# A change to a kernel

A Trainium2 kernel in Tile. Each change is traced through the code before it is run; then its result is given, and at the end why.

## The inputs

The reference program's inputs, by name, type and shape:

~~~text
L0_attn_u: float32 [2, 1024, 128]
L0_attn_W_in: float32 [772, 128]
L0_attn_conv_w: float32 [512, 4]
L0_attn_conv_b: float32 [512]
L0_attn_dt_bias: float32 [4]
L0_attn_A_log: float32 [4]
L0_attn_D: float32 [4]
L0_attn_norm_weight: float32 [256]
L0_attn_W_out: float32 [128, 256]
L0_ffn_w1: float32 [8, 128, 64]
L0_ffn_b1: float32 [8, 64]
L0_ffn_w2: float32 [8, 64, 128]
L0_ffn_b2: float32 [8, 128]
L0_ffn_centroids: float32 [8, 128]
L0_ffn_w_route: float32 [8, 128]
L1_attn_Wq: float32 [128, 128]
L1_attn_Wk: float32 [128, 128]
L1_attn_Wv: float32 [128, 128]
L1_attn_Wb: float32 [128]
L1_attn_ln_g: float32 [128]
L1_attn_ln_b: float32 [128]
L1_ffn_router_w: float32 [8, 128]
L1_ffn_experts_bias: float32 [8]
L1_ffn_w1: float32 [8, 128, 256]
L1_ffn_w3: float32 [8, 128, 256]
L1_ffn_w2: float32 [8, 256, 128]
L1_ffn_sw1: float32 [1, 128, 256]
L1_ffn_sw3: float32 [1, 128, 256]
L1_ffn_sw2: float32 [1, 256, 128]
L2_attn_ln_g: float32 [128]
L2_attn_ln_b: float32 [128]
L2_attn_w_qkv: float32 [128, 384]
L2_attn_b_qkv: float32 [384]
L2_attn_w_gate: float32 [128, 128]
L2_attn_b_gate: float32 [128]
L2_attn_w_proj: float32 [128, 128]
L2_attn_b_proj: float32 [128]
L2_ffn_norm1_w: float32 [128]
L2_ffn_Wq: float32 [128, 128]
L2_ffn_Wk: float32 [128, 32]
L2_ffn_Wv: float32 [128, 32]
L2_ffn_Wo: float32 [128, 128]
L2_ffn_norm2_w: float32 [128]
L2_ffn_router_w: float32 [128, 8]
L2_ffn_router_b: float32 [8]
L2_ffn_W1: float32 [8, 128, 512]
L2_ffn_b1: float32 [8, 512]
L2_ffn_W2: float32 [8, 128, 512]
L2_ffn_b2: float32 [8, 512]
L2_ffn_W3: float32 [8, 512, 128]
L2_ffn_b3: float32 [8, 128]
L3_attn_norm_w: float32 [128]
L3_attn_op_w: float32 [128, 128]
L3_attn_op_b: float32 [128]
L3_attn_f_in_w: float32 [514, 64]
L3_attn_f_conv_w: float32 [384, 4]
L3_attn_f_conv_b: float32 [384]
L3_attn_f_dt_bias: float32 [2]
L3_attn_f_A_log: float32 [2]
L3_attn_f_D: float32 [2]
L3_attn_f_gnorm_w: float32 [128]
L3_attn_f_outp_w: float32 [64, 128]
L3_attn_b_in_w: float32 [514, 64]
L3_attn_b_conv_w: float32 [384, 4]
L3_attn_b_conv_b: float32 [384]
L3_attn_b_dt_bias: float32 [2]
L3_attn_b_A_log: float32 [2]
L3_attn_b_D: float32 [2]
L3_attn_b_gnorm_w: float32 [128]
L3_attn_b_outp_w: float32 [64, 128]
L3_ffn_router_w: float32 [16, 128]
L3_ffn_router_bias: float32 [16]
L3_ffn_up_proj: float32 [16, 128, 64]
L3_ffn_gate_proj: float32 [16, 128, 64]
L3_ffn_down_proj: float32 [16, 64, 128]
L3_ffn_sh_gate: float32 [128, 128]
L3_ffn_sh_up: float32 [128, 128]
L3_ffn_sh_down: float32 [128, 128]
~~~

## The kernel

This version passes the check below. Parts that the changes do not touch are left out, as marked.

~~~python
from contextlib import ExitStack
from itertools import chain
import numpy as np
import concourse.bacc as bacc
import concourse.bass as bass
import concourse.tile as tile
from concourse import mybir
from concourse.bass_utils import run_bass_kernel_spmd
F32 = mybir.dt.float32
F32R = mybir.dt.float32r
I32 = mybir.dt.int32
AF = mybir.ActivationFunctionType
ALU = mybir.AluOpType
AX = mybir.AxisListType
PSUM = bass.MemoryType.PSUM
DRAM = bass.MemoryType.DRAM
P = 128
NB, SEQ = 2, 1024
T = NB * SEQ
NT = T // P
TPB = SEQ // P
G = 4
NG = NT // G
LATE = [b * NG // NB + n for n in range(NG // NB) for b in range(NB)]
# ... lines 25 to 29 left out
    def __init__(self):
        self.parts, self.at, self.n = [], {}, 0
    def add(self, name, a):
        a = np.asarray(a)
        rows, dims = a.shape[0], a.shape[1:]
        flat = np.zeros((P, int(np.prod(dims))), np.float32)
        flat[:rows] = a.reshape(rows, -1)
        self.at[name] = (rows, self.n, dims)
# ... lines 38 to 40 left out
        return np.ascontiguousarray(np.concatenate(self.parts, axis=1))
class View:
    def __init__(self, t, pack):
        self.t, self.at = t, pack.at
    def __getitem__(self, name):
        rows, off, dims = self.at[name]
# ... lines 47 to 99 left out
    copy = np.arange(32) // 8
# ... lines 101 to 154 left out
    wq = np.asarray(i["L2_ffn_Wq"]).reshape(P, 4, 4, 1, 8).transpose(0, 2, 1, 3, 4)
    k.add("wq", np.repeat(wq, 4, axis=3).reshape(P, 4, P))
    wk = np.asarray(i["L2_ffn_Wk"]).reshape(P, 4, 1, 8)
# ... lines 158 to 165 left out
    parts = [
        a("W1"),
        a("W2"),
        a("W3").reshape(8, 4, P, P).transpose(0, 2, 1, 3).reshape(8, P, 512),
        a("b1").reshape(8, 4, P).transpose(0, 2, 1),
        a("b2").reshape(8, 4, P).transpose(0, 2, 1),
        np.broadcast_to(a("b3")[:, None, :], (8, P, P)),
    ]
    return np.concatenate(parts, axis=2)
# ... lines 175 to 199 left out
    nw = np.asarray(i["L3_attn_norm_w"])
# ... lines 201 to 214 left out
class Kern:
    def __init__(self, tc, c):
        self.tc, self.nc, self.c = tc, tc.nc, c
        self.turn = 0
        self.table, self.users, self.ahead = None, [], None
    def phase(self, name):
        table = self.nc.scalar.preload_act_table_set(name)
        for op in self.users or [self.table] * (self.table is not None):
            self.behind(table, op)
        self.table, self.users = table, []
    def act(self, out, in_, func, **kw):
        op = self.nc.scalar.activation(out, in_, func, **kw)
        if self.table is not None:
            self.behind(op, self.table)
        self.users.append(op)
        return op
# ... lines 231 to 236 left out
        w, a = (pool.tile(shape, F32, name="nw" + n, tag="nw" + n + str(shape[-1]), bufs=2) for n in "wa")
        yield lambda: nc.vector.tensor_scalar(w, in_, 0.5 * mul, 0.5 * eps, ALU.mult, ALU.add)
        yield from self.newton_rounds(out, w, a)
    def newton_rounds(self, out, w, a):
        nc = self.nc
        yield lambda: nc.vector.tensor_scalar(out.bitcast(I32), w.bitcast(I32), -0.5, 1593268703.0, ALU.mult, ALU.add)
        for _ in range(3):
            yield lambda: nc.vector.tensor_mul(a, out, out)
            yield lambda: nc.vector.scalar_tensor_tensor(a, a, -1.0, w, ALU.mult, ALU.mult)
            yield lambda: nc.vector.scalar_tensor_tensor(out, a, 1.5, out, ALU.add, ALU.mult)
    def copy(self, out, in_):
        self.turn += 1
        if self.turn % 2:
            self.nc.scalar.copy(out, in_)
        else:
            self.nc.vector.tensor_copy(out, in_)
    def mm(self, out, lhsT, rhs, start=True, stop=True):
        op = self.nc.tensor.matmul(out, lhsT=lhsT, rhs=rhs, start=start, stop=stop)
        if self.ahead is not None:
            self.behind(op, self.ahead)
        self.latest = op
    def to_feature_major(self, ps, src, dst, g):
        pt = ps.tile([P, G, P], F32, name="tp", tag="ps")
        for j in range(G):
            self.nc.tensor.transpose(pt[:, j, :], src(g * G + j), self.c["ident"])
        self.copy(dst[:, g * G * P : (g + 1) * G * P], pt.rearrange("p a b -> p (a b)"))
    def rsqrt(self, out, in_, mul, eps):
        nc = self.nc
        nc.vector.tensor_scalar(out, in_, mul, eps, ALU.mult, ALU.add)
        self.act(out, out, AF.Sqrt)
        nc.vector.reciprocal(out, out)
    def powers(self, out, in_, mul, eps):
        self.nc.vector.tensor_scalar(out, in_, mul, eps, ALU.mult, ALU.add)
        self.act(out, out, AF.Ln)
# ... lines 271 to 278 stand in the diff
            nc.vector.bn_aggr(mv[:, j, :], st)
        if newton:
            self.newton(pool, rs, mv[:, :, 1], 1.0, eps)
        else:
            self.rsqrt(rs, mv[:, :, 1], 1.0, eps)
        return mv, rs
    def mean_squares(self, out, mv, rs):
        self.nc.vector.tensor_mul(out, mv[:, :, 1], rs)
        self.nc.vector.tensor_mul(out, out, rs)
    def normalise(self, pool, ps, x, xn, xT, xs=None, ms=None):
        for g in range(NG):
            mv, rs = self.moments(pool, lambda j: x[:, g * G + j, :], G, 1e-5, "ln")
            if ms is not None:
                self.mean_squares(ms[:, g * G : (g + 1) * G], mv, rs)
            for j in range(G):
                i = g * G + j
                self.nc.vector.tensor_scalar(xn[:, i, :], x[:, i, :], mv[:, j, 0:1], rs[:, j : j + 1], ALU.subtract, ALU.mult)
            if xs is not None:
                keep_rows(self, xs, xn, g)
            self.to_feature_major(ps, lambda i: xn[:, i, :], xT, g)
# ... lines 299 to 302 left out
        before, e, after = self.softplus_parts(pool, out, x, shape)
# ... lines 304 to 308 left out
    def softplus_parts(self, pool, out, x, shape):
# ... lines 310 to 312 left out
        before = [lambda: v.scalar_tensor_tensor(e, x, -1.0, x, ALU.mult, ALU.min)]
        after = [
            lambda: v.tensor_scalar_add(s, e, 2.0),
            lambda: v.reciprocal(s, s),
            lambda: v.tensor_mul(s, s, e),
            lambda: v.tensor_mul(s2, s, s),
            lambda: v.tensor_scalar_mul(q, s2, 1.0 / 17.0),
# ... lines 320 to 325 left out
    def top2(self, pool, lg, E, both=None):
        nc = self.nc
        n_tiles = lg.shape[1]
        big = [P, n_tiles, E]
# ... lines 330 to 349 left out
    def lead(self, pool, m1, m2, first):
        d = pool.tile([P, NT], F32, name="rd", tag="rd")
        self.behind(self.nc.vector.tensor_sub(d, m2, m1), first)
        return d
    def pair_softmax(self, pool, d):
        nc = self.nc
        w = pool.tile([P, NT], F32, name="rw", tag="rw")
        self.act(d, d, AF.Exp)
        nc.vector.tensor_scalar_add(w, d, 1.0)
        nc.vector.reciprocal(w, w)
        nc.vector.tensor_mul(d, d, w)
        return w, d
# ... lines 362 to 371 left out
        lg = pool.tile([P, NT, E], F32, name="lg", tag="lg")
# ... lines 373 to 376 left out
class StateSpace:
    def __init__(self, K, pool, ps, parts):
        self.K, self.pool, self.ps, self.parts = K, pool, ps, parts
        for k, m in enumerate(parts):
            m["state"], m["halo"], m["front"], m["decay"], m["key"] = {}, {}, {}, {}, k
    def steps(self, dt):
        K, pool, ps, parts = self.K, self.pool, self.ps, self.parts
# ... lines 384 to 390 left out
        flat = lambda a: a.rearrange("p a b -> p (a b)")
        for k, m in enumerate(parts):
            nc.vector.tensor_add(dtr[:, k], pdt[:, :, k * H : k * H + H], m["dt_bias"].unsqueeze(1).to_broadcast([P, NT, H]))
        every = lambda a: a.rearrange("p n a b -> p (n a b)")
# ... lines 395 to 409 left out
        K, pool, parts = self.K, self.pool, self.parts
# ... lines 411 to 418 left out
        K, v, parts = self.K, self.K.nc.vector, self.parts
        H, n = parts[0]["H"], len(parts)
        at = slice(b * TPB, (b + 1) * TPB)
        flat = lambda a: a[:, :, at, :].rearrange("p n a b -> p n (a b)")
        pdt = tmp.tile([P, TPB, n * H], F32, name="pdt", bufs=2)
        before = [lambda: v.tensor_mul(pdt, raw, scale.unsqueeze(2).to_broadcast([P, TPB, n * H]))]
        for k, m in enumerate(parts):
            before.append(lambda k=k, m=m: v.tensor_add(self.raw[:, k, at], pdt[:, :, k * H : k * H + H], m["dt_bias"].unsqueeze(1).to_broadcast([P, TPB, H])))
        first, e, after = K.softplus_parts(tmp, flat(self.dt), flat(self.raw), [P, n, TPB * H])
        for k, m in enumerate(parts):
            after.append(lambda k=k, m=m: v.scalar_tensor_tensor(self.dA[:, k, at], self.dt[:, k, at], -1.0, m["rate"].unsqueeze(1).to_broadcast([P, TPB, H]), ALU.mult, ALU.mult))
        return before + first, e, after
    def totals(self, b):
        K, parts, n = self.K, self.parts, len(self.parts)
        H = parts[0]["H"]
        at = slice(b * TPB, (b + 1) * TPB)
# ... lines 435 to 441 left out
    def stacked(self, units):
        K, ps = self.K, self.ps
        nc = K.nc
        W = G * P
# ... lines 446 to 471 left out
    def front(self, units, busy=False):
        nc, K, ps = self.K.nc, self.K, self.ps
        pool = nc.vector if busy else nc.gpsimd
        W = G * P
# ... lines 476 to 480 left out
            xr, xs, sz = tile("xr", [P, nx + 2, W + 3]), tile("xs", [P, nx + 2, W], 4), tile("sz", [P, nx, W], 4)
# ... lines 482 to 501 left out
        for (m, b, n), (_, xr, _, _, _) in zip(units, made):
# ... lines 503 to 516 left out
    def decay(self, m, b, n, home, bufs, busy=False):
        K, ps = self.K, self.ps
# ... lines 519 to 523 left out
        W = G * P
        tile = lambda name, shape, bufs=2: self.pool.tile(shape, F32, name="u" + name, tag="u" + name, bufs=bufs)
        bank = lambda name, shape=[P, W]: ps.tile(shape, F32, name=name, tag="ps")
# ... lines 527 to 546 left out
    def unit(self, m, b, n, busy=False):
        K, ps = self.K, self.ps
# ... lines 549 to 554 left out
        four = [P, G, P]
        W = G * P
        tile = lambda name, shape, bufs=2: self.pool.tile(shape, F32, name="u" + name, tag="u" + name, bufs=bufs)
        bank = lambda name, shape=[P, W]: ps.tile(shape, F32, name=name, tag="ps")
# ... lines 559 to 563 left out
        each = lambda a, k: a[:, i0 : i0 + G, 2 * k : 2 * k + 2].unsqueeze(3).to_broadcast([P, G, 2, 64])
# ... lines 565 to 567 left out
                nc.tensor.transpose(pt[:, j, :], tl(xs[:, k, :], j), c["ident"])
            if k < nx:
                nc.vector.tensor_mul(heads(xdt[:, k]), heads(pt), each(m["dt"], k))
                pool.tensor_mul(heads(xst[:, k]), heads(xdt[:, k]), each(m["rest"], k))
# ... lines 572 to 631 left out
        po = bank("pyo", four)
# ... lines 633 to 641 left out
def run(*parts):
    live = [iter(p) for p in parts]
    while live:
        for p in list(live):
            part = next(p, None)
            if part is None:
                live.remove(p)
            else:
                part()
def grp(a, g):
    return a[:, g * G : (g + 1) * G, :]
def layer0(K, x, xn, xT, w, e):
    nc, tc, c = K.nc, K.tc, K.c
    with ExitStack() as es:
        pa = es.enter_context(tc.tile_pool(name="a0", bufs=1))
        pf = es.enter_context(tc.tile_pool(name="f0", bufs=1))
        sa = es.enter_context(tc.tile_pool(name="sa0", bufs=5, space=PSUM))
        sf = es.enter_context(tc.tile_pool(name="sf0", bufs=3, space=PSUM))
        K.phase("sqrt_and_others")
        ms = pf.tile([P, NT], F32, name="ms")
# ... lines 662 to 687 left out
        space = StateSpace(K, pa, sa, [m])
# ... lines 689 to 697 left out
        big = [P, NT, 8]
        lg = pf.tile(big, F32, name="lg")
        nc.vector.tensor_mul(lg, pl[:, :, :8], rn.unsqueeze(2).to_broadcast(big))
        nc.vector.tensor_add(lg, lg, pl[:, :, 8:16])
        m1, m2, _ = K.top2(pf, lg, 8)
        keep = pf.tile(big, F32, name="keep")
# ... lines 704 to 719 left out
        high = pf.tile([32, P], F32R, name="b2h")
        nc.scalar.copy(high, e["b2"])
        nc.vector.scalar_tensor_tensor(b2, high.bitcast(F32), e["blow"], e["b2"], ALU.mult, ALU.add)
        acc = {}
        def experts(g):
# ... lines 725 to 731 left out
            for k in range(4):
                ph = sf.tile([P, 512], F32, name="ph", tag="ps")
                K.mm(ph, e["w1"][:, k * P : (k + 1) * P], xT[:, g * 512 : (g + 1) * 512])
                hT.append(pf.tile([P, 512], F32, name="hT", bufs=6))
# ... lines 736 to 739 left out
            po = sf.tile([P, G, P], F32, name="po", tag="ps")
# ... lines 741 to 746 left out
        for n in range(TPB // G):
            if n:
                K.phase("exp_and_others")
                together(*(space.decay(m, b, n, pa, 2) for b in range(NB)))
                K.phase("gelu_and_others")
            together(*(space.unit(m, b, n) for b in range(NB)))
            for g in LATE[n * NB : n * NB + NB]:
                experts(g)
        K.phase("silu_and_others")
        for g in LATE:
            K.act(acc[g], acc[g], AF.Silu)
# ... lines 758 to 778 stand in the diff
            for n in range(n0, min(n0 + 2, d.n)):
                d.load(loaded[n0][:, n - n0, :], n)
        def block(n0):
            if n0 == 0:
                load_rows(0)
# ... lines 784 to 786 left out
            pair = range(n0, min(n0 + 2, d.n))
# ... lines 788 to 795 left out
                nc.tensor.transpose(pt[:, r, :], xb[:, r, :], c["ident"])
# ... lines 797 to 799 left out
            put = sf.tile([P, 2, 2, P], F32, name="pub", tag="ps")[:, :m]
# ... lines 801 to 805 left out
            sg = pf.tile([P, 2, 2, P], F32, name="sgb", bufs=2)[:, :m]
            nc.scalar.activation(sg, pgt, AF.Silu)
            nc.vector.tensor_mul(hb, sg, put)
            po = sf.tile([P, 2, P], F32, name="pob", tag="ps")[:, :m, :]
            for r in range(m):
                for k in range(2):
                    K.mm(po[:, r, :], hb[:, r, k, :], tw[r][:, 512 + k * P : 512 + (k + 1) * P], k == 0, k == 1)
            yb = pf.tile([P, 2, P], F32, name="yb", bufs=4)[:, :m, :]
            K.copy(yb, po)
# ... lines 815 to 822 stand in the diff
        def shared(g):
            rhs = xT[:, g * 512 : (g + 1) * 512]
            hT = pe.tile([P, 2, 512], F32, name="hT")
            for k in range(2):
                pgt = sf.tile([P, 512], F32, name="pgt", tag="ps")
                put = sf.tile([P, 512], F32, name="put", tag="ps")
                K.mm(pgt, t13[:, 0, k * P : (k + 1) * P], rhs)
                K.mm(put, t13[:, 1, k * P : (k + 1) * P], rhs)
# ... lines 831 to 843 stand in the diff
            flat = lambda a: a.rearrange("p a b -> p (a b)")
            kr, vb, kb = tmp("kr"), tmp("vb"), tmp("kb")
            beta = pg.tile([P, G], F32, name="beta", bufs=2)
            kk = pg.tile([P, G], F32, name="kk", bufs=2)
            for j in range(G):
                i = g * G + j
                pk = sa.tile([P, 257], F32, name="pk", tag="ps")
                K.mm(pk, xT[:, i * P : (i + 1) * P], w["wkvb"])
# ... lines 852 to 865 left out
            pq = sa.tile([P, 512], F32, name="pq", tag="ps")
            K.mm(pq, w["wq"], xT[:, g * 512 : (g + 1) * 512])
            nc.scalar.mul(flat(grp(qT, g)), pq, float(P) ** -0.5)
            kT, kbT = tmp("kT"), tmp("kbT")
# ... lines 870 to 872 left out
                    nc.tensor.transpose(pt[:, j, :], src[:, j, :], c["ident"])
# ... lines 874 to 892 left out
                    nc.vector.tensor_sub(TTn, c["ident"].unsqueeze(1).to_broadcast(four), Lm)
                    pt = sa.tile(four, F32, name="pT0", tag="ps")
                    for j in range(G):
                        nc.tensor.transpose(pt[:, j, :], TTn[:, j, :], c["ident"])
# ... lines 897 to 954 left out
        def close(g):
            mv, rs = K.moments(pg, lambda j: o[:, g * G + j, :], G, 1e-5, "lo", True)
            for j in range(G):
                i = g * G + j
                nc.vector.tensor_scalar(o[:, i, :], o[:, i, :], mv[:, j, 0:1], rs[:, j : j + 1], ALU.subtract, ALU.mult)
            nc.gpsimd.tensor_mul(grp(o, g), grp(o, g), w["g"].unsqueeze(1).to_broadcast(four))
            nc.gpsimd.tensor_add(grp(o, g), grp(o, g), w["b"].unsqueeze(1).to_broadcast(four))
# ... lines 962 to 966 left out
        together(*(delta(g, b) for b, g in enumerate(LATE[NB:])))
        for g in LATE[:NB]:
            close(g)
        for t in range(G, TPB):
# ... lines 971 to 996 stand in the diff
                K.sumsq(keep, rs[:, i : i + 1], h[:, i, :])
            at = slice(gs[0] * G, gs[-1] * G + G)
            K.powers(rs[:, at], rs[:, at], 1.0 / P, 1e-6)
            for g in gs:
                normed[g] = keep.tile(four, F32, name="hn", bufs=2)
                for j in range(G):
                    i = g * G + j
                    nc.vector.scalar_tensor_tensor(normed[g][:, j, :], h[:, i, :], rs[:, i : i + 1], w["n2"], ALU.mult, ALU.mult)
                nc.sync.dma_start(inp["lists"][0].rearrange("(i p) d -> p i d", p=P)[:, g * G : (g + 1) * G, :], normed[g])
        def hidden_columns(g, ps, tag):
            pt = ps.tile(four, F32, name="tp", tag=tag)
# ... lines 1008 to 1034 stand in the diff
                    sc = e3.enter_context(tc.tile_pool(name="sc2", bufs=2, space=PSUM))
                    so = e3.enter_context(tc.tile_pool(name="so2", bufs=1, space=PSUM))
                    half = TPB * (TPB + 1) // 2
                    mid = TPB * (TPB + 1) - G * (G + 1) // 2
                    routed = [(half + 6, lambda: norm([0, 1])), (mid + 6, lambda: norm([3]))]
# ... lines 1040 to 1046 stand in the diff
            sa = e2.enter_context(tc.tile_pool(name="sa2", bufs=3, space=PSUM))
            sf = e2.enter_context(tc.tile_pool(name="sf2", bufs=5, space=PSUM))
            norm([2])
            K.table, K.users = None, []
            hidden_columns(2, sf, "ps")
            K.group_logits(sf, "ps", lg, hT, 2, w["wr"], w["br"], 8)
            with tc.tile_pool(name="r2", bufs=1) as pr:
                m1, m2, hot = K.top2(pr, lg, 8)
                d = Dispatch(K, pf, pr, sf, hot, 8, 2 * P, inp["lists"])
                w12 = K.pair_softmax(keep, K.lead(keep, m1, m2, d.last))
# ... lines 1057 to 1069 left out
                t = pf.tile([P, inp["rows"].shape[2]], F32, name="tw", bufs=3)
# ... lines 1071 to 1074 left out
                    nc.tensor.transpose(pt[:, r, :], xb[:, r, :], c["ident"])
# ... lines 1076 to 1080 left out
                    p2 = sf.tile([P, 2, 2 * P], F32, name="p2", tag="ps")
# ... lines 1082 to 1084 left out
                        sg = pf.tile([P, 2 * P], F32, name="sg", bufs=3)
                        nc.scalar.activation(sg, p1[:, k - k0, :], AF.Silu, bias=t[:, 1536 + k : 1537 + k])
                        nc.vector.scalar_tensor_tensor(hh[:, k, :], p2[:, k - k0, :], t[:, 1540 + k : 1541 + k], sg, ALU.add, ALU.mult)
                po = sf.tile([P, 2, P], F32, name="po", tag="ps")
# ... lines 1089 to 1095 left out
        K.table, K.users = None, []
        rows = es.enter_context(tc.tile_pool(name="y2", reuse_waits="tile", bufs=1))
        def gather(g):
            parts = list(d.fetch(rows, h, g, w12))
            parts[-1:] = [lambda last=parts[-1]: (last(), K.act(grp(h, g), grp(h, g), AF.Silu))]
            return parts
        def close(g):
            yield lambda: nc.vector.tensor_mul(grp(h, g), grp(h, g), grp(s, g))
            yield lambda: nc.vector.tensor_add(grp(x, g), grp(x, g), grp(h, g))
        last(gather, close)
class Dispatch:
    def __init__(self, K, keep, pool, ps, chosen, E, R, lists, room=None):
        self.K, self.n, self.R, self.E = K, blocks_of(R, E), R, E
# ... lines 1109 to 1111 left out
        big = [P, E, NT]
        flat = lambda a: a.rearrange("p a b -> p (a b)")
        turned = lambda a: a.rearrange("p e t -> p t e")
# ... lines 1115 to 1190 left out
    def fetch(self, pool, acc, g, weights, ring=("yt", 4)):
        nc, tc = self.K.nc, self.K.tc
        slots = self.ys.rearrange("(k i p) d -> p k i d", k=2, p=P)
        for k, wk in enumerate(weights):
            y = pool.tile([P, G, P], F32, name="yt", tag=ring[0], bufs=ring[1])
            d = nc.sync.dma_start(y, slots[:, k, g * G : (g + 1) * G, :])
            for q in self.out:
                tc.add_manual_dep(d.ins, q.ins.name, mybir.DependencyInfo(mybir.DependencyClass.Sync, mybir.DependencyReason.DATA), reason="slots of any block")
            for j in range(G):
                i = g * G + j
                yield lambda i=i, row=y[:, j, :], wk=wk: self.K.add_scaled(acc, i, row, wk[:, i : i + 1])
def keep_rows(K, xs, src, g):
    K.nc.sync.dma_start(xs.rearrange("(i p) d -> p i d", p=P)[:, g * G : (g + 1) * G, :], grp(src, g))
def linear_attention(K, pa, sa, xT, r2, w, s, last):
# ... lines 1205 to 1214 left out
    for g in range(NG):
# ... lines 1216 to 1283 left out
        K.copy(aT, pt)
        pp = sa.tile(four, F32, name="pproj", tag="ps")
        for j in range(G):
            K.mm(pp[:, j, :], aT[:, j, :], w["wp"])
        nc.vector.tensor_add(grp(s, g), pp, w["bp"].unsqueeze(1).to_broadcast(four))
        yield
class Attention:
# ... lines 1291 to 1346 stand in the diff
            m = min(512, sb * P - a)
            k = min(4, 1 << (512 // m).bit_length() - 1)
            out += [(a, m, j, k, g, False) for j in range(0, 4, k) for g in range(4)]
        return out
    def maxima(self, sb, shared, sm):
        K, pf, qT, kT = self.K, self.pf, self.qT, self.kT
# ... lines 1353 to 1359 left out
        def bank(a, m, j, k, g, masked):
# ... lines 1361 to 1364 left out
            def scores():
                if not masked:
                    tile.append(sm.tile([P, 512], F32, name="pm", tag="pm"))
                rows = slice(32 * g, 32 * g + 32)
# ... lines 1369 to 1411 left out
    def values(self, sb, tb, prs, so):
        if tb == 0:
            self.po = so.tile([P, 4, P], F32, name="pat", tag="pat")
# ... lines 1415 to 1419 left out
    def close(self, sb, sm):
# ... lines 1421 to 1423 left out
        at = pf.tile([P, P], F32, name="at", bufs=2)
        aT = pf.tile([P, P], F32, name="aT", bufs=2)
        def first():
# ... lines 1427 to 1432 left out
            nc.vector.tensor_mul(at.rearrange("p (g j d) -> p g j d", j=4, d=8), hv[:, :, :, :8], rec.unsqueeze(3).to_broadcast([P, 4, 4, 8]))
        def second():
            pt = sm.tile([P, P], F32, name="patT", tag="pm")
            nc.tensor.transpose(pt, at, c["ident"])
            nc.scalar.copy(aT, pt)
        def third():
            ph = sm.tile([P, P], F32, name="pho", tag="pm")
# ... lines 1440 to 1456 stand in the diff
    plan = []
    for n, (b, sb) in enumerate(tiles):
        plan.append(dict(zip(("masked", "plain", "largest", "turn"), seqs[b].maxima(sb, shared, sm))))
        plan[-1]["due"] = first[n] - (2 if n < 3 else 3)
    later = {}
    for s, part in fill:
# ... lines 1463 to 1478 left out
    def run(parts):
        for t in parts:
            if isinstance(t, dict):
                t["turn"]()
                t["turn"] = None
            else:
                t()
# ... lines 1486 to 1493 left out
    def finish(s):
        for n, p in ready:
            if p["largest"] and (n < 4 or plan[n - 4]["turn"] is None):
                p["largest"]()
                p["largest"] = None
                later.setdefault(max(s + 1, first[n] - 1), []).append(p)
        ready.clear()
    def phase(units):
        for a in range(0, len(units), 3):
            whole(units[a : a + 3])
            rows(units[a : a + 3])
# ... lines 1505 to 1510 left out
    for s, (b, sb, tb) in enumerate(steps):
        A = seqs[b]
# ... lines 1513 to 1530 left out
        def last(A=A, s=s, sb=sb, tb=tb, prs=A.pr):
            A.values(sb, tb, prs, so)
            if tb == sb:
                for n, part in enumerate(A.close(sb, sm)):
                    later.setdefault(s + 3 + n, []).append(part)
# ... lines 1536 to 1538 left out
class Layer3:
    def __init__(self, K, es, x, xn, xT, w, inp):
        self.K, self.x, self.xn, self.xT, self.w, self.inp = K, x, xn, xT, w, inp
        self.es = es
    def front(self, gather, close):
# ... lines 1544 to 1546 left out
        self.pa = pa = es.enter_context(tc.tile_pool(name="a3", reuse_waits="tile", bufs=1, side="right"))
        self.sa = sa = es.enter_context(tc.tile_pool(name="sa3", bufs=4, space=PSUM))
        self.sf = sf = es.enter_context(tc.tile_pool(name="sf3", bufs=3, space=PSUM))
        tmp = es.enter_context(tc.tile_pool(name="t3", reuse_waits="tile", bufs=1, side="right"))
# ... lines 1551 to 1555 left out
        x3 = tc.tile_pool(name="x3", reuse_waits="tile", bufs=1, side="right")
# ... lines 1557 to 1573 left out
        def stats(g):
            b = g * G // TPB
            if b not in mean:
                mean[b] = tmp.tile([P, TPB, 2], F32, name="lnmv", bufs=2)
            for i in range(g * G, g * G + G):
                st = st_of[i] = tmp.tile([P, 6], F32, name="lnst", bufs=8)
                yield lambda st=st, i=i: nc.vector.bn_stats(st, x[:, i, :])
            for i in range(g * G, g * G + G):
                yield lambda st=st_of[i], i=i: nc.vector.bn_aggr(mean[b][:, i - b * TPB, :], st)
        def roots(b):
            var, each = mean[b][:, :, 1], [P, 2, TPB]
            w, a = (tmp.tile(each, F32, name="nw" + n, bufs=2) for n in "wa")
            both, pair = factors[:, :, of(b)], rs[:, of(b)]
            v = nc.vector
            yield lambda: v.tensor_scalar(w[:, 0], var, 0.5, 0.5e-5, ALU.mult, ALU.add)
            yield lambda: v.tensor_scalar(w[:, 1], var, 0.5 * (1.0 + 1e-5), 0.5e-10, ALU.mult, ALU.add)
            yield from K.newton_rounds(both, w, a)
            yield lambda: v.tensor_mul(a[:, 0], w[:, 0], both[:, 0])
            yield lambda: v.scalar_tensor_tensor(pair, a[:, 0], 2.0, pair, ALU.mult, ALU.mult)
        def scaled(g):
            r, b = factors[:, 0], g * G // TPB
            for i in range(g * G, g * G + G):
                yield lambda i=i: nc.vector.tensor_scalar(xn[:, i, :], x[:, i, :], mean[b][:, i - b * TPB, 0:1], r[:, i : i + 1], ALU.subtract, ALU.mult)
# ... lines 1597 to 1703 left out
    def rest(self, out):
# ... lines 1705 to 1708 left out
        pf = es.enter_context(tc.tile_pool(name="f3", reuse_waits="tile", bufs=1))
        we = inp["experts"](pf)
        pe = es.enter_context(tc.tile_pool(name="e3", reuse_waits="tile", bufs=1))
# ... lines 1712 to 1764 left out
        def turned(g, ring):
            pt = ring.tile(four, F32, name="pacc", tag="ps")
            for j in range(G):
                i = g * G + j
                nc.tensor.transpose(pt[:, j, :], xT[:, i * P : (i + 1) * P], c["ident"])
            return pt
        def finish(g, by):
            nc.vector.tensor_add(grp(x, g), grp(x, g), grp(s0, g))
            by.dma_start(out[:, g * G : (g + 1) * G, :], grp(x, g))
# ... lines 1774 to 1802 left out
def build(tc, io, packs):
    nc = tc.nc
    with ExitStack() as ctx:
        pool = ctx.enter_context(tc.tile_pool(name="const", bufs=1))
        x = pool.tile([P, NT, P], F32, name="x")
        src = io["x"].rearrange("b (t p) d -> p (b t) d", p=P)
        for g in range(NG):
            nc.sync.dma_start(grp(x, g), src[:, g * G : (g + 1) * G, :])
        xn = pool.tile([P, NT, P], F32, name="xn")
        xT = pool.tile([P, T], F32, name="xT")
# ... lines 1813 to 1817 left out
        dram = ctx.enter_context(tc.tile_pool(name="lists", bufs=1, space=DRAM))
        lists = {n: dram.tile([rows, P], F32, name=n) for n, rows in (("xs", T), ("ys", 2 * T))}
        lists["gt"] = dram.tile([16, T], F32, name="gt")
        views = {}
        with tc.tile_pool(name="const0", bufs=1) as pool0:
            w0 = load(pool0, "l0")
            e0 = load(pool0, "e0")
            layer0(K, x, xn, xT, w0, e0)
        later = ctx.enter_context(tc.tile_pool(name="const3", bufs=1))
        views["l3"] = load(later, "l3")
# ... lines 1828 to 1837 stand in the diff
    packs = {"c": const_pack(), "l0": pack_l0(i), "e0": pack_e0(i), "l1": pack_l1(i), "l2": pack_l2(i), "l3": pack_l3(i), "x3": pack_x3(i), "e3": pack_e3(i)}
    arrays = {n: k.array() for n, k in packs.items()}
    arrays.update(rows1=rows_l1(i), rows2=rows_l2(i))
    arrays["x"] = np.ascontiguousarray(i["L0_attn_u"])
    for n in ("sw1", "sw3", "sw2"):
        arrays[n] = np.ascontiguousarray(i["L1_ffn_" + n])
    nc = bacc.Bacc("TRN2", target_bir_lowering=False, num_devices=1)
    io = {n: nc.dram_tensor(f"in_{n}", a.shape, F32, kind="ExternalInput").ap() for n, a in arrays.items()}
    io["out"] = nc.dram_tensor("out", (NB, SEQ, P), F32, kind="ExternalOutput").ap()
# ... lines 1847 to 1850 left out
~~~

## The check

Each version is built for the chip and then run in the instruction-level simulator with its race detector on. The run must end, and the outputs must be finite and agree with the reference within bounds. A version can fail by a data race, a semaphore race, a deadlock, NaN or inf, wrong values, a read of memory that it has not written, or a refusal by the build. The simulator fills memory that was never written with NaN and refuses most reads of bytes that still belong to an earlier tile. Tile gives a tile its slot at its first write; tiles of one tag take their slots in the order in which the code first writes them, while other ready work may be reordered; a deadlock over slots is found when the kernel is built.

## Change 1, to the kernel above

~~~diff
--- before.py
+++ after.py
@@ -271,8 +271,8 @@
         self.act(out, out, AF.Exp, scale=-0.5)
     def moments(self, pool, src, n, eps, tag, newton=False):
         nc = self.nc
-        mv = pool.tile([P, n, 2], F32, name=tag + "mv", tag=tag + "mv")
-        rs = pool.tile([P, n], F32, name=tag + "rs", tag=tag + "rs")
+        mv = pool.tile([P, n, 2], F32, name=tag + "mv", tag=tag + "mv", bufs=2)
+        rs = pool.tile([P, n], F32, name=tag + "rs", tag=tag + "rs", bufs=2)
         for j in range(n):
             st = pool.tile([P, 6], F32, name=tag + "st", tag=tag + "st", bufs=4)
             nc.vector.bn_stats(st, src(j))
@@ -758,21 +758,22 @@
             nc.vector.tensor_mul(grp(s, g), grp(s, g), acc[g])
             nc.vector.tensor_add(grp(x, g), grp(x, g), grp(s, g))
         K.table, K.users = None, []
-def layer1(K, x, xn, xT, w, inp):
+def layer1(K, x, xn, xT, w, inp, follow):
     nc, tc, c = K.nc, K.tc, K.c
     four = [P, G, P]
-    with ExitStack() as es:
+    with ExitStack() as over, ExitStack() as es:
+        sf = over.enter_context(tc.tile_pool(name="sf1", bufs=4, space=PSUM))
+        pk = over.enter_context(tc.tile_pool(name="w1", bufs=1, side="right"))
         pa = es.enter_context(tc.tile_pool(name="a1", bufs=1))
         pg = es.enter_context(tc.tile_pool(name="g1", bufs=1))
         pf = es.enter_context(tc.tile_pool(name="f1", bufs=1))
         sa = es.enter_context(tc.tile_pool(name="sa1", bufs=4, space=PSUM))
-        sf = es.enter_context(tc.tile_pool(name="sf1", bufs=4, space=PSUM))
         K.normalise(pf, sf, x, xn, xT, inp["lists"][0])
         with tc.tile_pool(name="r1", bufs=1) as pr:
             m1, m2, hot = K.top2(pr, K.logits(pr, sf, xT, w["wr"], w["br"], 8), 8)
-            d = Dispatch(K, pf, pr, sf, hot, 8, P, inp["lists"])
-            w12 = K.pair_softmax(pf, K.lead(pf, m1, m2, d.last))
-        pe = es.enter_context(tc.tile_pool(name="e1", bufs=1))
+            d = Dispatch(K, pk, pr, sf, hot, 8, P, inp["lists"])
+            w12 = K.pair_softmax(pk, K.lead(pk, m1, m2, d.last))
+        pe = over.enter_context(tc.tile_pool(name="e1", bufs=1, side="right"))
         loaded = {}
         def load_rows(n0):
             loaded[n0] = pf.tile([P, 2, P], F32, name="xb", bufs=3)
@@ -815,8 +816,8 @@
             for r, n in enumerate(pair):
                 d.store(yb[:, r, :], n)
         acc = pe.tile([P, NT, P], F32, name="acc")
-        t13 = pf.tile([P, 2, 256], F32, name="t13")
-        t2 = pf.tile([P, 2, P], F32, name="t2")
+        t13 = pe.tile([P, 2, 256], F32, name="t13")
+        t2 = pe.tile([P, 2, P], F32, name="t2")
         nc.sync.dma_start(t13[:, 0, :], inp["sw1"][0])
         nc.sync.dma_start(t13[:, 1, :], inp["sw3"][0])
         nc.sync.dma_start(t2, inp["sw2"][0].rearrange("(k p) m -> p k m", p=P))
@@ -831,13 +832,14 @@
                 sg = pe.tile([P, 512], F32, name="sg")
                 nc.scalar.activation(sg, pgt, AF.Silu)
                 nc.vector.tensor_mul(hT[:, k, :], sg, put)
+                yield
             po = sf.tile(four, F32, name="po", tag="ps")
             for j in range(G):
                 for k in range(2):
                     K.mm(po[:, j, :], hT[:, k, j * P : (j + 1) * P], t2[:, k, :], k == 0, k == 1)
-            K.copy(grp(acc, g), po)
-        big = lambda n: pa.tile([P, NT, P], F32, name=n)
-        kn, qT, WT, TV, AT = big("kn"), big("qT"), big("WT"), big("TV"), big("AT")
+            nc.scalar.copy(grp(acc, g), po)
+        big = lambda n, pool=pa: pool.tile([P, NT, P], F32, name=n)
+        kn, qT, WT, TV, AT = big("kn"), big("qT"), big("WT", pe), big("TV"), big("AT")
         o = WT
         def delta(g, side):
             tmp = lambda n, bufs=2: pg.tile(four, F32, name=n, tag=n, bufs=bufs)
@@ -971,26 +973,116 @@
             scan(t)
         for g in LATE[NB:]:
             close(g)
-        for g in range(NG):
-            shared(g)
+        es.close()
         K.table, K.users = None, []
-        for g in LATE:
-            run(d.fetch(pe, acc, g, w12))
-            K.act(grp(acc, g), grp(acc, g), AF.Silu)
-            nc.vector.tensor_mul(grp(acc, g), grp(acc, g), grp(o, g))
-            nc.vector.tensor_add(grp(x, g), grp(x, g), grp(acc, g))
-def layer2(K, x, xn, xT, w, inp, last):
-    nc, tc, c = K.nc, K.tc, K.c
-    four = [P, G, P]
-    flat = lambda a: a.rearrange("p a b -> p (a b)")
-    with ExitStack() as es:
-        keep = es.enter_context(tc.tile_pool(name="k2", bufs=1))
-        s = keep.tile([P, NT, P], F32, name="s")
-        h = keep.tile([P, NT, P], F32, name="h")
-        hT = keep.tile([P, T], F32, name="hnT")
-        rs = keep.tile([P, NT], F32, name="rs")
-        lg = keep.tile([P, NT, 8], F32, name="lg")
-        r2 = keep.tile([P, NT], F32, name="r2")
+        def gather(g):
+            parts = list(d.fetch(pe, acc, g, w12))
+            parts[-1:] = [lambda last=parts[-1]: (last(), K.act(grp(acc, g), grp(acc, g), AF.Silu))]
+            return parts
+        def finish(g):
+            yield lambda: nc.vector.tensor_mul(grp(acc, g), grp(acc, g), grp(o, g))
+            yield lambda: nc.vector.tensor_add(grp(x, g), grp(x, g), grp(acc, g))
+        follow(sf, shared, gather, finish)
+class Layer2:
+    def __init__(self, K, es, x, xn, xT, w, inp):
+        self.K, self.es, self.x, self.xn, self.xT, self.w, self.inp = K, es, x, xn, xT, w, inp
+    def front(self, sf, shared, gather, close):
+        K, es, x, xn, xT, w = self.K, self.es, self.x, self.xn, self.xT, self.w
+        nc, tc, c = K.nc, K.tc, K.c
+        four = [P, G, P]
+        v = nc.vector
+        self.keep = keep = es.enter_context(tc.tile_pool(name="k2", reuse_waits="tile", bufs=1))
+        self.s = s = keep.tile([P, NT, P], F32, name="s")
+        self.h = h = keep.tile([P, NT, P], F32, name="h")
+        self.hT = hT = keep.tile([P, T], F32, name="hnT")
+        self.rs = keep.tile([P, NT], F32, name="rs")
+        self.lg = keep.tile([P, NT, 8], F32, name="lg")
+        factors = keep.tile([P, 3, NT], F32, name="ars")
+        self.r2 = factors[:, 2]
+        self.e1 = e1 = es.enter_context(ExitStack())
+        self.pf = pf = e1.enter_context(tc.tile_pool(name="f2", reuse_waits="tile", bufs=1))
+        self.seqs = seqs = [Attention(K, pf, xn, w, h, b) for b in range(NB)]
+        self.shared = constants(K, pf, w)
+        of = lambda b: slice(b * TPB, (b + 1) * TPB)
+        mean, st_of = {}, {}
+        with tc.tile_pool(name="sn2", bufs=4, space=PSUM) as sn, tc.tile_pool(name="p2", reuse_waits="tile", bufs=1) as pp:
+            n1 = w["n1"].rearrange("p (f two) -> p f two", two=2)
+            room = s.rearrange("p a b -> p (a b)").rearrange("p (n t f) -> p n t f", n=4, f=64)
+            turn = {}
+            for n, (name, a) in enumerate((("cos", 0), ("sin", 0), ("cos", 1), ("sin", 1))):
+                turn[name, a] = room[:, n]
+                nc.gpsimd.tensor_mul(turn[name, a], w[name], n1[:, :, a].unsqueeze(1).to_broadcast([P, TPB, 64]))
+            def stats(g):
+                b = g * G // TPB
+                if b not in mean:
+                    mean[b] = pp.tile([P, TPB, 2], F32, name="lnmv", bufs=2)
+                for i in range(g * G, g * G + G):
+                    st = st_of[i] = pp.tile([P, 6], F32, name="lnst", bufs=8)
+                    yield lambda st=st, i=i: v.bn_stats(st, x[:, i, :])
+                for i in range(g * G, g * G + G):
+                    yield lambda st=st_of[i], i=i: v.bn_aggr(mean[b][:, i - b * TPB, :], st)
+            def roots(b):
+                var, each = mean[b][:, :, 1], [P, 3, TPB]
+                q, a = (pp.tile(each, F32, name="nw" + n, bufs=2) for n in "wa")
+                every, pair = factors[:, :, of(b)], factors[:, 1:, of(b)]
+                for n, (by, eps) in enumerate(((1.0, 1e-5), (1.0 + 1e-6, 1e-11), (1.0 + 1e-5, 1e-10))):
+                    yield lambda n=n, by=by, eps=eps: v.tensor_scalar(q[:, n], var, 0.5 * by, 0.5 * eps, ALU.mult, ALU.add)
+                yield from K.newton_rounds(every, q, a)
+                yield lambda: v.tensor_mul(a[:, 0], q[:, 0], factors[:, 0, of(b)])
+                yield lambda: v.scalar_tensor_tensor(pair, a[:, 0].unsqueeze(1).to_broadcast([P, 2, TPB]), 2.0, pair, ALU.mult, ALU.mult)
+            def scaled(g):
+                b = g * G // TPB
+                for i in range(g * G, g * G + G):
+                    yield lambda i=i: v.tensor_scalar(xn[:, i, :], x[:, i, :], mean[b][:, i - b * TPB, 0:1], factors[:, 0, i : i + 1], ALU.subtract, ALU.mult)
+            def turned(g, ring):
+                a = seqs[g * G // TPB]
+                a.columns(ring, a.rotated(pp, g * G % TPB, factors[:, 1], turn), hT, g * G % TPB)
+            def projected(g, ring):
+                return seqs[g * G // TPB].project(pp, ring, hT, g * G % TPB)
+            with tc.manual_schedule(engines={mybir.EngineType.DVE}):
+                run(shared(0), shared(1))
+                run(gather(0))
+                run(shared(2))
+                run(close(0))
+                run(stats(0))
+                run(gather(1))
+                run(close(1))
+                run(stats(1))
+                run(roots(0))
+                run(scaled(0))
+                run(scaled(1))
+                turned(0, sn)
+                turned(1, sn)
+                run(shared(3))
+                run(gather(2))
+                run(close(2))
+                run(stats(2))
+                run(gather(3))
+                run(close(3))
+                run(stats(3))
+                run(projected(0, sn))
+                run(roots(1))
+                run(scaled(2))
+                run(scaled(3))
+                turned(2, sf)
+                turned(3, sf)
+                run(projected(1, sn))
+                run(projected(2, sf))
+                run(projected(3, sf))
+            K.phase("natural_log_exp_and_others")
+            for rate, log in self.inp["rates"]:
+                K.act(rate, log, AF.Exp)
+            for g in range(NG):
+                pt = (sn, sf)[g % 2].tile(four, F32, name="tp", tag="ps")
+                for j in range(G):
+                    nc.tensor.transpose(pt[:, j, :], xn[:, g * G + j, :], c["ident"])
+                nc.scalar.copy(xT[:, g * G * P : (g + 1) * G * P], pt.rearrange("p a b -> p (a b)"))
+    def rest(self, last):
+        K, es, x, xn, xT, w, inp = self.K, self.es, self.x, self.xn, self.xT, self.w, self.inp
+        keep, s, h, hT, rs, lg, r2 = self.keep, self.s, self.h, self.hT, self.rs, self.lg, self.r2
+        nc, tc, c = K.nc, K.tc, K.c
+        four = [P, G, P]
+        flat = lambda a: a.rearrange("p a b -> p (a b)")
         normed = {}
         def norm(gs):
             for i in range(gs[0] * G, gs[-1] * G + G):
@@ -1008,27 +1100,11 @@
             for j in range(G):
                 nc.tensor.transpose(pt[:, j, :], normed[g][:, j, :], c["ident"])
             K.copy(hT[:, g * G * P : (g + 1) * G * P], flat(pt))
-        with ExitStack() as e1:
-            pf = e1.enter_context(tc.tile_pool(name="f2", bufs=1))
-            K.phase("sqrt_and_others")
-            seqs = [Attention(K, pf, xn, w, h, b) for b in range(NB)]
-            ms = keep.tile([P, NT], F32, name="ms")
-            with tc.tile_pool(name="sn2", bufs=8, space=PSUM) as sn, tc.tile_pool(name="p2", bufs=1) as pp:
-                n1 = w["n1"].rearrange("p (f two) -> p f two", two=2)
-                turn = {}
-                for n, a in (("cos", 0), ("sin", 0), ("cos", 1), ("sin", 1)):
-                    turn[n, a] = pp.tile([P, TPB, 64], F32, name=f"{n}{a}")
-                    nc.gpsimd.tensor_mul(turn[n, a], w[n], n1[:, :, a].unsqueeze(1).to_broadcast([P, TPB, 64]))
-                K.normalise(pp, sn, x, xn, xT, None, ms)
-                K.rsqrt(r2, ms, 1.0, 1e-5)
-                for a in seqs:
-                    a.prepare(pp, sn, ms, turn)
-            for rate, log in inp["rates"]:
-                nc.scalar.activation(rate, log, AF.Exp)
+        with self.e1 as e1:
+            pf, seqs = self.pf, self.seqs
             pl = e1.enter_context(tc.tile_pool(name="l2", bufs=1))
             for a in seqs:
                 a.loop = pl
-            K.phase("natural_log_exp_and_others")
             with tc.manual_schedule(engines={mybir.EngineType.PE}):
                 with ExitStack() as e3:
                     sm = e3.enter_context(tc.tile_pool(name="sm2", bufs=3, space=PSUM))
@@ -1040,7 +1116,7 @@
                     for g, s0 in ((0, half + 9), (1, half + 11), (3, mid + 9)):
                         routed.append((s0, lambda g=g: hidden_columns(g, sm, "pm")))
                         routed.append((s0 + 3, lambda g=g: K.group_logits(sm, "pm", lg, hT, g, w["wr"], w["br"], 8)))
-                    softmax_attention(K, pf, sm, sc, so, seqs, routed)
+                    softmax_attention(K, pf, sm, sc, so, seqs, self.shared, routed)
         with ExitStack() as e2:
             pa = e2.enter_context(tc.tile_pool(name="a2", bufs=1))
             pf = e2.enter_context(tc.tile_pool(name="m2", bufs=1))
@@ -1291,56 +1367,53 @@
     def __init__(self, K, pf, xn, w, h, b):
         self.K, self.pf, self.xn, self.w, self.h, self.b = K, pf, xn, w, h, b
         self.mT, self.ao = {}, {}
-    def parts(self, pp, dst, src, low):
-        high = pp.tile([P, 512], F32R, name="high", tag="high", bufs=2)
-        self.K.nc.scalar.copy(high, src)
-        self.K.nc.vector.scalar_tensor_tensor(dst, high.bitcast(F32), low, src, ALU.mult, ALU.add)
-    def prepare(self, pp, sc, ms, turn):
-        K, pf, xn, w, b = self.K, self.pf, self.xn, self.w, self.b
-        nc, c = K.nc, K.c
+        self.qT = pf.tile([P, 4, SEQ], F32R, name="qT", bufs=2)
+        self.kT = pf.tile([P, SEQ], F32R, name="kT", bufs=2)
+        self.va = va = pf.tile([P, TPB, 4, 32], F32, name="va", bufs=2)
+        K.nc.gpsimd.memset(va, 0.0)
+        K.nc.gpsimd.memset(va[:, :, :, 8], 1.0)
+    def rotated(self, pp, t0, ars, turn):
+        K, xn = self.K, self.xn
+        nc = K.nc
         four = [P, G, P]
-        xrT = pp.tile([P, SEQ], F32, name="xrT", bufs=2)
-        rs = pp.tile([P, TPB], F32, name="ars", bufs=2)
-        for g in range(TPB // G):
-            tiles = range(b * TPB + g * G, b * TPB + g * G + G)
-            gr = rs[:, g * G : (g + 1) * G]
-            K.rsqrt(gr, ms[:, tiles.start : tiles.stop], 1.0, 1e-6)
-            xw = pp.tile(four, F32, name="xw", bufs=2)
-            for j, i in enumerate(tiles):
-                nc.scalar.activation(xw[:, j, :], xn[:, i, :], AF.Copy, scale=gr[:, j : j + 1])
-            pair = xw.rearrange("p t (f two) -> p t f two", two=2)
-            xe, xo = pair[:, :, :, 0], pair[:, :, :, 1]
-            at = slice(g * G, g * G + G)
-            cose, sine, coso, sino = (turn[n, a][:, at, :] for a in range(2) for n in ("cos", "sin"))
-            xr = pp.tile(four, F32, name="xr", bufs=2)
-            t2 = pp.tile([P, G, 64], F32, name="t2", bufs=2)
-            t3 = pp.tile([P, G, 64], F32, name="t3", bufs=2)
-            nc.gpsimd.tensor_mul(xr[:, :, :64], xe, cose)
-            nc.gpsimd.tensor_mul(t2, xo, sino)
-            nc.gpsimd.tensor_sub(xr[:, :, :64], xr[:, :, :64], t2)
-            nc.gpsimd.tensor_mul(xr[:, :, 64:], xe, sine)
-            nc.gpsimd.tensor_mul(t3, xo, coso)
-            nc.gpsimd.tensor_add(xr[:, :, 64:], xr[:, :, 64:], t3)
-            K.to_feature_major(sc, lambda i: xr[:, i % G, :], xrT, g)
-        self.qT = qT = pf.tile([P, 4, SEQ], F32R, name="qT", bufs=2)
-        self.kT = kT = pf.tile([P, SEQ], F32R, name="kT", bufs=2)
-        self.va = va = pf.tile([P, TPB, 4, 32], F32, name="va", bufs=2)
-        nc.gpsimd.memset(va, 0.0)
-        nc.gpsimd.memset(va[:, :, :, 8], 1.0)
-        for g in range(TPB // G):
-            cols = slice(g * 512, (g + 1) * 512)
-            pk = sc.tile([P, 512], F32, name="pk", tag="ps")
-            K.mm(pk, w["wk"], xrT[:, cols])
-            self.parts(pp, kT[:, cols], pk, w["klow"])
-            for j in range(4):
-                pq = sc.tile([P, 512], F32, name="pq", tag="ps")
-                K.mm(pq, w["wq"][:, j, :], xrT[:, cols])
-                self.parts(pp, qT[:, j, cols], pq, w["qlow"])
-            pv = sc.tile([P, G, 32], F32, name="pv", tag="ps")
-            for j in range(G):
-                i = g * G + j
-                K.mm(pv[:, j, :], xrT[:, i * P : (i + 1) * P], w["wv"])
-            nc.vector.tensor_copy(va[:, g * G : (g + 1) * G, :, :8], pv.rearrange("p t (g d) -> p t g d", d=8))
+        xw = pp.tile(four, F32, name="xw", bufs=2)
+        for j in range(G):
+            i = self.b * TPB + t0 + j
+            nc.scalar.activation(xw[:, j, :], xn[:, i, :], AF.Copy, scale=ars[:, i : i + 1])
+        pair = xw.rearrange("p t (f two) -> p t f two", two=2)
+        xe, xo = pair[:, :, :, 0], pair[:, :, :, 1]
+        cose, sine, coso, sino = (turn[n, a][:, t0 : t0 + G, :] for a in range(2) for n in ("cos", "sin"))
+        xr = pp.tile(four, F32, name="xr", bufs=2)
+        t2 = pp.tile([P, G, 64], F32, name="t2", bufs=2)
+        t3 = pp.tile([P, G, 64], F32, name="t3", bufs=2)
+        nc.gpsimd.tensor_mul(xr[:, :, :64], xe, cose)
+        nc.gpsimd.tensor_mul(t2, xo, sino)
+        nc.gpsimd.tensor_sub(xr[:, :, :64], xr[:, :, :64], t2)
+        nc.gpsimd.tensor_mul(xr[:, :, 64:], xe, sine)
+        nc.gpsimd.tensor_mul(t3, xo, coso)
+        nc.gpsimd.tensor_add(xr[:, :, 64:], xr[:, :, 64:], t3)
+        return xr
+    def columns(self, ring, xr, xrT, t0):
+        nc, c = self.K.nc, self.K.c
+        pt = ring.tile([P, G, P], F32, name="tp", tag="ps")
+        for j in range(G):
+            nc.tensor.transpose(pt[:, j, :], xr[:, j, :], c["ident"])
+        at = self.b * SEQ + t0 * P
+        nc.scalar.copy(xrT[:, at : at + 512], pt.rearrange("p a b -> p (a b)"))
+    def project(self, pp, ring, xrT, t0):
+        K, w = self.K, self.w
+        at = self.b * SEQ + t0 * P
+        src, cols = xrT[:, at : at + 512], slice(t0 * P, t0 * P + 512)
+        for dst, by, low in ((self.kT[:, cols], w["wk"], w["klow"]), *((self.qT[:, j, cols], w["wq"][:, j, :], w["qlow"]) for j in range(4))):
+            pq = ring.tile([P, 512], F32, name="pq", tag="ps")
+            K.mm(pq, by, src)
+            high = pp.tile([P, 512], F32R, name="high", tag="high", bufs=2)
+            K.nc.scalar.copy(high, pq)
+            yield lambda dst=dst, high=high, low=low, pq=pq: K.nc.vector.scalar_tensor_tensor(dst, high.bitcast(F32), low, pq, ALU.mult, ALU.add)
+        pv = ring.tile([P, G, 32], F32, name="pv", tag="ps")
+        for j in range(G):
+            K.mm(pv[:, j, :], src[:, j * P : (j + 1) * P], w["wv"])
+        yield lambda: K.nc.vector.tensor_copy(self.va[:, t0 : t0 + G, :, :8], pv.rearrange("p t (g d) -> p t g d", d=8))
     def banks(self, sb):
         out = [(sb * P, P, 0, 4, g, True) for g in range(4)]
         for a in range(0, sb * P, 512):
@@ -1440,17 +1513,21 @@
             K.mm(ph, aT, w["wo"])
             nc.vector.tensor_add(self.h[:, i, :], ph, self.xn[:, i, :])
         return first, second, third
-def softmax_attention(K, pf, sm, sc, so, seqs, fill):
+def constants(K, pf, w):
     nc, c = K.nc, K.c
     four = [P, G, P]
     shared = {n: pf.tile(s, F32R, name=n + "R") for n, s in (("ident", [P, P]), ("ones", [P, P]), ("nge", four), ("nle", four))}
-    nc.vector.tensor_copy(shared["ident"], c["ident"])
-    nc.vector.tensor_copy(shared["ones"], c["ones"])
+    nc.scalar.copy(shared["ident"], c["ident"])
+    nc.scalar.copy(shared["ones"], c["ones"])
     for n in ("nge", "nle"):
-        nc.vector.tensor_copy(shared[n], seqs[0].w[n].unsqueeze(1).to_broadcast(four))
+        nc.scalar.copy(shared[n], w[n].unsqueeze(1).to_broadcast(four))
     shared["mp"] = [pf.tile(four, F32R, name=f"mp{n}") for n in range(4)]
     for t in shared["mp"]:
-        nc.vector.memset(t.bitcast(F32), 0.0)
+        nc.gpsimd.memset(t.bitcast(F32), 0.0)
+    return shared
+def softmax_attention(K, pf, sm, sc, so, seqs, shared, fill):
+    nc, c = K.nc, K.c
+    four = [P, G, P]
     tiles = shared["order"] = [(0, n) for n in range(TPB)] + [(1, n) for n in (*range(G, TPB), *range(G - 1, -1, -1))]
     steps = [(b, sb, tb) for b, sb in tiles for tb in range(sb + 1)]
     first = [steps.index((b, sb, 0)) for b, sb in tiles]
@@ -1828,10 +1905,12 @@
         pair = lists["xs"], lists["ys"]
         with tc.tile_pool(name="const2", bufs=1) as pool0:
             views.update((n, load(pool0, n)) for n in ("l1", "l2"))
-            layer1(K, x, xn, xT, views["l1"], {"rows": io["rows1"], "lists": pair, **{n: io[n] for n in ("sw1", "sw3", "sw2")}})
             rates = {d: later.tile([P, 2], F32, name=d + "rate") for d in "fb"}
             third = Layer3(K, ctx, x, xn, xT, views["l3"], {"rates": rates, "load": lambda pool: load(pool, "x3", nc.sync), "experts": lambda pool: load(pool, "e3", nc.sync), "gates": lists["gt"]})
-            layer2(K, x, xn, xT, views["l2"], {"rows": io["rows2"], "lists": pair, "rates": [(rates[d], views["l3"][d + "A_log"]) for d in "fb"]}, third.front)
+            with ExitStack() as held:
+                second = Layer2(K, held, x, xn, xT, views["l2"], {"rows": io["rows2"], "lists": pair, "rates": [(rates[d], views["l3"][d + "A_log"]) for d in "fb"]})
+                layer1(K, x, xn, xT, views["l1"], {"rows": io["rows1"], "lists": pair, **{n: io[n] for n in ("sw1", "sw3", "sw2")}}, second.front)
+                second.rest(third.front)
         third.rest(io["out"].rearrange("b (t p) d -> p (b t) d", p=P))
 def kernel(**inputs):
     i = {n: np.asarray(a) for n, a in inputs.items()}
~~~

### Trace

1. Hunks in order.
- `moments`: `mv` and `rs` get `bufs=2`.
- `layer1` head: stacks `over` and `es`. `sf1` (4 PSUM banks), `w1` and `e1` go into `over`, the last two with `side="right"`. Dispatch state and `w12` move to `pk`.
- `t13` and `t2` move to `pe`.
- `shared` becomes a generator and evacuates with `nc.scalar.copy`. `WT` (alias `o`) moves to `pe`.
- `layer1` tail: `es.close()`, then `follow(sf, shared, gather, finish)`.
- `Layer2.front`: pools k2, f2, sn2 (4 banks), p2. `turn` tables sit inside `s`. `factors` is [P,3,NT]. The DVE order is manual. `hT` holds the rotated columns. `xT` is rewritten at the end.
- `rest`: the old prologue is removed, and `self.shared` is passed on.
- `Attention`: `prepare` is split into `rotated`, `columns` and `project`. qT, kT and va are allocated in `__init__`.
- `constants`: copies move to ScalarE, memsets to GpSimd.
- `build`: Layer2 lives on the `held` stack.

2. Is `shared` fully executed by `run`? It is now a generator with a bare `yield` inside `for k in range(2)`, so each yield gives `None`. `run` does `part = next(p, None)` and then `if part is None: live.remove(p)`.
- For `run(shared(0), shared(1))`, `live` is [s0, s1]. The first `next` on s0 allocates `hT`. It runs trip k=0: `pgt`, `put`, `sg` and `tensor_mul(hT[:, 0, :], sg, put)`. It then yields `None`, which is also the sentinel, so s0 is removed.
- s1 behaves the same way, and so do `run(shared(2))` and `run(shared(3))`.
- Trip k=1, the `po` matmuls and `nc.scalar.copy(grp(acc, g), po)` are never traced for any g.
- `delta` and `unit` are driven by `together`, a different function. `front` calls `run`, whose text is printed in full and is not touched by the diff.
- The other generators given to `run` (`stats`, `roots`, `scaled`, `project`, `finish`) yield lambdas, so they run to the end.

3. Who writes `acc` before its first read? `acc = pe.tile([P, NT, P], F32, name="acc")` is created after `block` is defined. In the passing version its first writer was `K.copy(grp(acc, g), po)` in `shared`, for g = 0..3, ahead of `run(d.fetch(pe, acc, g, w12))`. After step 2 that writer is gone.
- `gather(0)` lists `d.fetch`, which yields `add_scaled(acc, i, row, wk[:, i:i+1])` for k = 0, 1 and i = 0..3.
- The body of `add_scaled` is left out. Its call carries no first-trip flag, and it is identical for k=0 and k=1.
- Both experts' rows and the shared expert's result must survive in `acc`. The call therefore has to take `acc[:, i, :]` as an input.
- The first such read is i=0, k=0 in `run(gather(0))`. No printed line writes `acc[:, 0, :]` before it.
- The bytes of `e1` lie on the right side, opened after `r1` closes. Earlier pools (const0 and layer0's) have occupied SBUF, so the bytes are either never written or belong to an earlier tile. Which case applies cannot be read from the printed lines. In both cases the instruction reads memory that this tile has not written.

4. Does the truncated `shared` stall on slots? For g=0, `hT` (bufs=1) is written in half 0 and never read. `sg` is written by ScalarE and read by `tensor_mul`. `pgt` and `put` are read once each. A release depends on a tile's accessors, so `hT` of g=0 frees after its single write and g=1 takes the slot. The manual DVE order has mul(g=0) before mul(g=1), and `sg` of g=1 waits only on mul(g=0). The chain is linear and has no cycle.

5. PSUM banks.
- During layer1: sf1 4 + sa1 4 = 8.
- `es.close()` frees sa1, so front holds sf1 4 + sn2 4 = 8.
- sn2 closes at the end of `front`, and sf1 closes when `layer1` returns. `rest` then opens sm2 with 3 buffers, sc2 with 2 and so2 with 1, with both gone.
- In `project`, `pq` is read by the ScalarE copy and then by a DVE op that needs `high`. The two reads of the bank are ordered through `high`, and the DVE op has one PSUM input.

6. Pool order. On the left side, k2, f2 and p2 open after a1, g1 and f1 close. On the right side, w1 and e1 close with `over`, before Layer3's right pools open. In PSUM, sf1 is below sa1 and sn2, and is released last. k2 holds s, h and hT at 8 KiB each. f2 holds qT at 2×16 KiB, kT at 2×4 KiB, va at 2×4 KiB, and the constants at about 13 KiB. e1 holds acc and WT at 8 KiB each, yt at 8 KiB, and about 10 KiB of small tiles. The const pack sizes are left out, so the total cannot be formed. Whether Dispatch keeps anything of `pf` after `es.close()` is also in lines left out. `d.fetch` uses `self.ys`, `self.out`, `pe` and `w12`, which is in `pk`.

7. `turn` inside `s`. `s` flattens to 2048 columns, and n=4, f=64 gives t=8=TPB, so the shape matches [P,TPB,64]. GpSimd writes all four tables before `rotated` reads them. `linear_attention` writes `s` later, and Tile tracks that write-after-read on the same tile.

8. `factors`.
- Row 0 is rsqrt(var+1e-5) = r.
- The old `ms` was var·r². rsqrt(ms+1e-6) = sqrt(var+1e-5) · rsqrt(var(1+1e-6)+1e-11).
- `a[:,0]` = 0.5(var+1e-5)·r, and the factor 2.0 gives sqrt(var+1e-5). Rows 1 and 2 match, with 1e-11 and 1e-10.
- `turned(0)` and `turned(1)` read columns 0..7 after `roots(0)`. `turned(2)` and `turned(3)` read columns 8..15 after `roots(1)`.
- `lnst` has bufs=8 with 4 live per group. `lnmv` has bufs=2 for two sequences.

9. `xT` and `hT`. `shared(3)` reads `xT[:, 1536:2048]` before the final loop rewrites `xT`. `scaled` overwrites `xn`, which layer1 no longer reads. `columns` writes `hT` at 0, 512, 1024 and 1536 for g = 0..3, and each `project` reads the same range afterwards. `hidden_columns` overwrites it only in `rest`.

10. `constants` and rings. ScalarE already writes F32R in `nc.scalar.copy(high, ...)`, and these copies have SBUF on both sides. The GpSimd memsets target SBUF through an F32 bitcast. `high` (bufs=2) is consumed by the yielded DVE op before the generator advances, so its ring cannot close on itself. `xr` (bufs=2) is consumed by `columns` inside the same `turned` call.

11. Weighing. The fault of steps 2 and 3 is independent of the schedule: the only writer of `acc` is never traced. No build refusal follows from the printed lines. The first bad instruction is `add_scaled(acc, 0, ...)` in `gather(0)`, which reads unwritten or foreign bytes. NaN in `x` and in the outputs would follow only if that read were let through, so it ranks second. The forecast is a failure by a read of unwritten memory.

Verdict before the run: it reads memory that it has not written, or goes out of bounds (chance of passing: 3 in 100).

### Result

The version read memory that it had not written, or went out of bounds.

~~~text
RuntimeError: Attempt to read data for sbuf tensor acc_1734 (id: 247) accessed memory that's potentially conflicting with
  - don_1621 (line 1191, 
~~~

## Trying a fix

Steps 2 and 3 found this fault. The message's sbuf tensor acc_1734 is the `acc` that `add_scaled` reads in `gather(0)`, still unwritten; don_1621 (line 1191) is the earlier tile named for its bytes, and the message is cut after it. The bare `yield` must hand `run` something other than `None` that can be called.

~~~diff
--- before.py
+++ after.py
@@ -832,6 +832,5 @@
                 sg = pe.tile([P, 512], F32, name="sg")
                 nc.scalar.activation(sg, pgt, AF.Silu)
-                nc.vector.tensor_mul(hT[:, k, :], sg, put)
-                yield
+                yield lambda k=k, sg=sg, put=put: nc.vector.tensor_mul(hT[:, k, :], sg, put)
             po = sf.tile(four, F32, name="po", tag="ps")
             for j in range(G):
~~~

Each `next` now gives a callable, so `shared` reaches its `po` matmuls and the copy into `acc` before each `gather`. The multiply is issued by `run` before the generator advances. The risk is the shared rings: with `run(shared(0), shared(1))`, `hT` has one buffer and both generators interleave, so tile 1's `hT` is written between half 0 and half 1 of tile 0. If its declaration has no `bufs=2`, the slots deadlock. Chance of passing: 12 in 100.

The patched version deadlocked.

~~~text
DeadlockException: Deadlock detected!
Tile yt_4231 (needed by I-4232, InstDMACopy from kernel.py::1271) is waiting for a slot of tag 'yt' (without tag= or offset=, a tile's tag is its name) of pool 'e1' (bufs=4); all of that tag's slots are held by yt_4061, yt_4063, yt_4114, yt_4116.
Tile hT_4019 (needed by I-4026, InstTensorTensor from kernel.py::834) is waiting for a slot of tag 'hT' (without tag= or offset=, a tile's tag is its name) of pool 'e1' (bufs=1); all of that tag's slots are held by hT_4011.
Tile sg_4031 (needed by I-4032, InstActivation from kernel.py::833) is waiting for a slot of tag 'sg' (without tag= or offset=, a tile's tag is its name) of pool 'e1' (bufs=1); all of that tag's slots are held by sg_4024.
[cut]
~~~

### A second try, on top of the first

The first fault is gone and a second shows, which the early end of `shared` hid: the cause held, but the patch fell short. I-4026 (line 834) is the first multiply of `shared(1)`. It needs hT_4019, while `shared(0)` holds hT_4011 in the only slot of 'hT' until its `po` matmuls have read both halves. The second half waits in the manual DVE order behind I-4026: `run` alternates, so a cycle closes. sg_4031, of the second half of `shared(0)`, waits for sg_4024, which I-4026 reads. yt_4231, likely of `gather(2)`, waits for rows added later in that DVE order. The rest is cut. A repair must give `hT` two buffers, 4 KiB more per partition, or trace one group to its end first. Running the groups apart costs no space; the other calls already do so.

~~~diff
--- before.py
+++ after.py
@@ -1040,5 +1040,6 @@
                 return seqs[g * G // TPB].project(pp, ring, hT, g * G % TPB)
             with tc.manual_schedule(engines={mybir.EngineType.DVE}):
-                run(shared(0), shared(1))
+                run(shared(0))
+                run(shared(1))
                 run(gather(0))
                 run(shared(2))
~~~

The order is now both multiplies of group 0, its `po` matmuls and copy, then group 1, so `hT` and `sg` need one slot each. Each `gather` takes two of the four `yt` slots and its adds follow before the next one. In `front`, each remaining wait points back in program order. No tile grows. What remains is a fault beyond `gather(0)` that the unwritten read hid, in values or in left-out lines. Chance of passing: 80 in 100.

The patched version passed the check.

The run confirms both patches together: `acc` is written before `gather(0)` and no slot cycle is left. The order of the two groups was not tested without the lambda, and the patched version was not run on a chip. It cures the fault, and gives up only the interleaving of groups 0 and 1. Keeping that would need `bufs=2` on `hT`, untested. That the adds wait on VectorE rests on the left-out body of `add_scaled`.

## Why change 1 failed

The first rule comes from the code: `run` calls `next(p, None)` and removes a part when the result `is None`, so a bare `yield` ends the part. In the earlier kernel `shared(g)` was a plain call, so its copy filled `acc` before `d.fetch`.

The second rule is about slots. Under `manual_schedule` VectorE keeps the traced order. Where two parts run in turn and share a one-slot tag, the second part's first write must not stand ahead of work that the first part needs to release the slot. The plain calls, one group after another, protected `hT` too.

By the code, a chip would be harmed by the first fault: the shared expert's result is never computed, and stale bytes in `acc` pass through the adds, the `Silu` and the product with `o` into `x`.

The trace in hindsight. Step 2 decided it: the bare `yield` meets the `None` sentinel of `run`. Step 3 followed it to the read of `acc`.

Step 3 rested on the left-out body of `add_scaled`; the message confirms that `acc` is read, and settles that the bytes belonged to an earlier tile. Step 11 is wrong to call the lost copy the only writer of `acc`: the `Silu` in `gather` and the multiply in `finish` write it too, but only after the first read. The lost copy is the one printed writer that should come before that read, as step 3 has it. Step 4 weighed the slots of the truncated `shared` only; the run of the first try showed that the whole of it, interleaved, deadlocks on `hT`. Step 6 left space and Dispatch's use of `pf` open; the patched version settles both for the build and simulator.

To carry over. When a function is turned into a generator, check what its driver does with each yielded value: a driver using `next(p, None)` that drops a part on `None` drops it at a bare `yield`. Then list the writes after that `yield` and find who first reads those tiles. Where the driver takes parts in turn, count the slots of each tag that they share against the fixed order of the engine.
